# Gate and token-number loads of the expert block pipeline moved from the sync queue to the GpSimd queue

A Trainium2 kernel in raw Bass, reviewed for correctness before it was run.

## The reference

~~~python
import numpy as np
import jax
import jax.numpy as jnp
def _softmax(x, axis=-1):
    return jax.nn.softmax(x, axis=axis)
def _gelu(x):
    return jax.nn.gelu(x, approximate=True)
def _silu(x):
    return jax.nn.silu(x)
def _sigmoid(x):
    return jax.nn.sigmoid(x)
def _layernorm(x, axis=-1, eps=1e-05):
    m = jnp.mean(x, axis=axis, keepdims=True)
    v = jnp.var(x, axis=axis, keepdims=True)
    return (x - m) / jnp.sqrt(v + eps)
def _scatter_add(tgt, idx, src, axis=0):
    return tgt.at[idx].add(src)
def _segment_sum(src, seg, n):
    return jax.ops.segment_sum(src, seg, n)
kernel_name = 'mk_xattn_ffn_d1_seqx_r4_f3a2e8'
def setup_inputs(seed: int=0):
    np.random.seed(seed)
    _w = jnp.asarray
    def _rec_inputs():
        import jax
        import jax.numpy as jnp
        _rk = jax.random.key(seed)
        x = 7.22e-05 + 1 * jax.random.normal(jax.random.fold_in(_rk, 1), (8, 256, 256), jnp.float32)
        _lenS = 256 - jax.random.randint(jax.random.fold_in(_rk, 7), (8,), 0, max(1, 256 // 4) + 1, jnp.int32)
        _lenS2 = 256 - jax.random.randint(jax.random.fold_in(_rk, 8), (8,), 0, max(1, 256 // 4) + 1, jnp.int32)
        _ctx_1024P = jax.random.normal(jax.random.fold_in(_rk, 11), (8, 16, 256), jnp.float32)
        _ctx_1024c = jax.random.dirichlet(jax.random.fold_in(_rk, 511), 0.3 * jnp.ones((16,), jnp.float32), (8, 256))
        _ctx_1024t = jnp.einsum('bsk,bkd->bsd', _ctx_1024c, _ctx_1024P)
        _ctx_1024t = _ctx_1024t * jax.lax.rsqrt(jnp.mean(jnp.square(_ctx_1024t)) + 1e-12) * 0.953939
        ctx_1024 = 4.13588e-05 + 0.999923 * (_ctx_1024t + 0.3 * jax.random.normal(jax.random.fold_in(_rk, 611), (8, 256, 256), jnp.float32))
        _validS = jnp.arange(256)[None, :] < _lenS[:, None]
        _validS2 = jnp.arange(256)[None, :] < _lenS2[:, None]
        _causal = jnp.tril(jnp.ones((256, 256), dtype=bool))
        mask_Bx1x1xS2_fk0 = jnp.where(jnp.broadcast_to(_validS2[:, None, None, :], (8, 1, 1, 256)), 0.0, 1.0).astype(jnp.float32)
        return (x, ctx_1024, mask_Bx1x1xS2_fk0)
    x, ctx_1024, mask_Bx1x1xS2_fk0 = _rec_inputs()
    def _L0_xattn_setup():
        import jax, jax.numpy as jnp
        import numpy as np
        NUM_HEADS = 16
        MODEL_DIM = 256
        DEPTH = MODEL_DIM // NUM_HEADS
        def _split_heads(x):
            B, S, _ = x.shape
            return x.reshape(B, S, NUM_HEADS, DEPTH).transpose(0, 2, 1, 3)
        key = jax.random.key(seed)
        ks = jax.random.split(key, 12)
        B, S, D = (4, 512, MODEL_DIM)
        scale = 1.0 / np.sqrt(D)
        inp = {'query': jax.random.normal(ks[0], (B, S, D), jnp.float32), 'key': jax.random.normal(ks[1], (B, S, D), jnp.float32), 'value': jax.random.normal(ks[2], (B, S, D), jnp.float32), 'mask': jax.random.randint(ks[3], (B, 1, 1, S), 0, 2).astype(jnp.float32), 'Wq': jax.random.normal(ks[4], (D, D), jnp.float32) * scale, 'bq': jnp.zeros((D,), jnp.float32), 'Wk': jax.random.normal(ks[5], (D, D), jnp.float32) * scale, 'bk': jnp.zeros((D,), jnp.float32), 'Wv': jax.random.normal(ks[6], (D, D), jnp.float32) * scale, 'bv': jnp.zeros((D,), jnp.float32), 'Wo': jax.random.normal(ks[7], (D, D), jnp.float32) * scale, 'bo': jnp.zeros((D,), jnp.float32)}
        return inp
    _L0_xattn_all = _L0_xattn_setup()
    _L0_xattn_in = {k: v for k, v in _L0_xattn_all.items() if k in ('Wq', 'bq', 'Wk', 'bk', 'Wv', 'bv', 'Wo', 'bo')}
    del _L0_xattn_all
    def _L0_ffn_setup():
        import jax, jax.numpy as jnp
        import numpy as np
        N_EMBD = 256
        N_EXP = 8
        TOP_K = 2
        CAPACITY = 1024
        D_FF = 3 * N_EMBD
        key = jax.random.key(seed)
        k1, k2, k3, k4 = jax.random.split(key, 4)
        x = jax.random.normal(k1, (8, 512, N_EMBD), dtype=jnp.float32)
        w_gate = jax.random.normal(k2, (N_EMBD, N_EXP), dtype=jnp.float32) * 0.02
        c_fc = jax.random.normal(k3, (N_EXP, N_EMBD, D_FF), dtype=jnp.float32) * 0.02
        c_proj = jax.random.normal(k4, (N_EXP, D_FF // 2, N_EMBD), dtype=jnp.float32) * 0.02
        return {'x': x, 'w_gate': w_gate, 'c_fc': c_fc, 'c_proj': c_proj}
    _L0_ffn_all = _L0_ffn_setup()
    _L0_ffn_in = {k: v for k, v in _L0_ffn_all.items() if k in ('w_gate', 'c_fc', 'c_proj')}
    del _L0_ffn_all
    return {'x': x, 'ctx_1024': ctx_1024, 'mask_Bx1x1xS2_fk0': mask_Bx1x1xS2_fk0, 'L0_xattn_Wq': _L0_xattn_in['Wq'], 'L0_xattn_bq': _L0_xattn_in['bq'], 'L0_xattn_Wk': _L0_xattn_in['Wk'], 'L0_xattn_bk': _L0_xattn_in['bk'], 'L0_xattn_Wv': _L0_xattn_in['Wv'], 'L0_xattn_bv': _L0_xattn_in['bv'], 'L0_xattn_Wo': _L0_xattn_in['Wo'], 'L0_xattn_bo': _L0_xattn_in['bo'], 'L0_ffn_w_gate': _L0_ffn_in['w_gate'], 'L0_ffn_c_fc': _L0_ffn_in['c_fc'], 'L0_ffn_c_proj': _L0_ffn_in['c_proj']}
def reference(x, ctx_1024, mask_Bx1x1xS2_fk0, L0_xattn_Wq, L0_xattn_bq, L0_xattn_Wk, L0_xattn_bk, L0_xattn_Wv, L0_xattn_bv, L0_xattn_Wo, L0_xattn_bo, L0_ffn_w_gate, L0_ffn_c_fc, L0_ffn_c_proj):
    import jax
    import jax.numpy as jnp
    def _L0_xattn_ref(query, key, value, mask, Wq, bq, Wk, bk, Wv, bv, Wo, bo):
        import jax, jax.numpy as jnp
        import numpy as np
        NUM_HEADS = 16
        MODEL_DIM = 256
        DEPTH = MODEL_DIM // NUM_HEADS
        def _split_heads(x):
            B, S, _ = x.shape
            return x.reshape(B, S, NUM_HEADS, DEPTH).transpose(0, 2, 1, 3)
        q = _split_heads(query @ Wq + bq)
        k = _split_heads(key @ Wk + bk)
        v = _split_heads(value @ Wv + bv)
        logits = jnp.einsum('bhqd,bhkd->bhqk', q, k) / jnp.sqrt(jnp.float32(DEPTH))
        logits = logits + mask * -1000000000.0
        attn = jax.nn.softmax(logits, axis=-1)
        ctx = jnp.einsum('bhqk,bhkd->bhqd', attn, v)
        B, H, Sq, d = ctx.shape
        concat = ctx.transpose(0, 2, 1, 3).reshape(B, Sq, H * d)
        return concat @ Wo + bo
    def _L0_ffn_ref(x, w_gate, c_fc, c_proj):
        import jax, jax.numpy as jnp
        import numpy as np
        N_EMBD = 256
        N_EXP = 8
        TOP_K = 2
        CAPACITY = 1024
        D_FF = 3 * N_EMBD
        B, T, d = x.shape
        N = B * T
        xf = x.reshape(N, d)
        scores = jax.nn.softmax(xf @ w_gate, axis=-1)
        weights, idx = jax.lax.top_k(scores, TOP_K)
        flat_e = idx.reshape(-1)
        tok = jnp.repeat(jnp.arange(N), TOP_K)
        oh = jax.nn.one_hot(flat_e, N_EXP, dtype=jnp.int32)
        pos = (jnp.cumsum(oh, axis=0) * oh).sum(-1) - 1
        valid = pos < CAPACITY
        pos_c = jnp.where(valid, pos, 0)
        vmask = valid.astype(x.dtype)[:, None]
        exp_x = jnp.zeros((N_EXP, CAPACITY, d), x.dtype)
        exp_x = exp_x.at[flat_e, pos_c].add(xf[tok] * vmask)
        h = jnp.einsum('ecd,edf->ecf', exp_x, c_fc)
        a, g = jnp.split(h, 2, axis=-1)
        h = jax.nn.silu(a) * g
        exp_out = jnp.einsum('ecf,efd->ecd', h, c_proj)
        gathered = exp_out[flat_e, pos_c]
        w = weights.reshape(-1)[:, None] * vmask
        out = (gathered * w).reshape(N, TOP_K, d).sum(axis=1)
        return out.reshape(B, T, d)
    x = x + _L0_xattn_ref(_layernorm(x, axis=-1), ctx_1024, ctx_1024, mask_Bx1x1xS2_fk0, L0_xattn_Wq, L0_xattn_bq, L0_xattn_Wk, L0_xattn_bk, L0_xattn_Wv, L0_xattn_bv, L0_xattn_Wo, L0_xattn_bo)
    x = x + _L0_ffn_ref(_layernorm(x, axis=-1), L0_ffn_w_gate, L0_ffn_c_fc, L0_ffn_c_proj)
    return x
_drawn_inputs = setup_inputs
def setup_inputs(seed=0):
    import zlib
    import numpy as np
    out = dict(_drawn_inputs(seed))
    spreads = {'L0_xattn_bq': (0.0, 0.386),
     'L0_xattn_bk': (0.0, 0.8),
     'L0_xattn_bv': (0.0, 0.1),
     'L0_xattn_bo': (0.0, 0.1)}
    factors = {'L0_ffn_w_gate': 8.0, 'L0_ffn_c_fc': 8.0, 'L0_ffn_c_proj': 8.0}
    for name, (base, spread) in spreads.items():
        noise = np.random.default_rng([zlib.crc32(name.encode()), seed]).standard_normal(out[name].shape)
        drawn = base * np.exp(spread * noise) if base else spread * noise
        out[name] = jnp.asarray(drawn.astype(out[name].dtype))
    for name, factor in factors.items():
        out[name] = (out[name] * factor).astype(out[name].dtype)
    return out
~~~

## The kernel before

This version passed the check below.

Parts that the change does not touch are left out, as marked.

~~~python
from contextlib import ExitStack
import numpy as np
import concourse.bass as bass
from concourse import mybir
F32 = mybir.dt.float32
BF16 = mybir.dt.bfloat16
U32 = mybir.dt.uint32
I32 = mybir.dt.int32
ALU = mybir.AluOpType
ACT = mybir.ActivationFunctionType
AX = mybir.AxisListType
P = 128
B, S, D, H = 8, 256, 256, 16
DH = D // H
E, TOPK, CAP = 8, 2, 1024
FF = 384
NT = B * S // P
TB = S // P
KC = D // P
FC = FF // P
UNITS = 16
NPROB = 4
EPS = 1e-5
MASK_BIG = -1e9
RW = D + 2
PAD_TOK = B * S
XROWS = E * CAP + 3 * P
SLOT_LOST = 1 << 17
MAXPAIR = (B * S * TOPK // P + E - 1 + 1) // 2
MAXBLK = 2 * MAXPAIR + 2
LATE = 4
PADS = 15
AHEAD = 8
KNOWN = B - 2
PEELED = AHEAD
RESTBLK = MAXBLK - AHEAD
MATCH_K = (0, 1, 0)
MATCH_Q = (1, 0, 0)
ROWS3 = 3 * DH
KQ_LOADS = 9
R_MASK = 6 * DH
R_MAX = R_MASK + 3
R_END = R_MAX + 3
AT = {
# ... lines 45 to 48 left out
    "copy rows": 10, "max rows 0": 11, "max rows 1": 4, "gate exps": 13,
    "split 0": 7, "split 1": 0, "slots": 2, "stats1": 1, "product 0": 10, "product 1": 2,
    "residual": 6, "normalize2": 8, "choice": 12, "gates": 15, "table": 2,
    "start of 1": 7,
    "values": 2,
}
MISC_PLAN = (("PF", -2), ("NM1", 0), ("WO", -1), ("V", 1), ("NM0", 1), ("X2", -1), ("LG", -1))
PROJECTION = ("CT", "XT", "K", "Q")
ITERATIONS = range(-2, B + 1)
# ... lines 58 to 63 left out
def misc_at(it, unit):
# ... lines 65 to 70 left out
    if it == B - 1 and unit == AT["CNT"]:
        pieces.append(("CNT", KNOWN))
    if it == B and unit == UNITS - 1:
        pieces.append(("PF", B - 1))
    return pieces
MISC_ORDER = [piece for it in ITERATIONS for u in range(UNITS) for piece in misc_at(it, u)] + [("CNT", B)]
MISC_NO = {piece: k for k, piece in enumerate(MISC_ORDER)}
def by_chunk(ap):
    return ap.rearrange("p (c t) -> p c t", c=KC)
def later(t, least):
    return not isinstance(t, int) or t >= least
def program(nc, x, ctx_in, mask, Wq, bq, Wk, bk, Wv, bv, Wo, bo, w_gate, c_fc, c_proj, out):
# ... lines 83 to 86 left out
    slots = nc.dram_tensor("slots", (XROWS, RW), F32, kind="Internal").ap()
    mparts_d = nc.dram_tensor("mparts_d", (B, 3, S), BF16, kind="Internal").ap()
    kparts_d = [nc.dram_tensor(f"kparts_d{i}", (KC, P, 3, S), BF16, kind="Internal").ap() for i in range(2)]
    qparts_d = [nc.dram_tensor(f"qparts_d{i}", (KC, P, 3, S), BF16, kind="Internal").ap() for i in range(2)]
    with ExitStack() as es:
        def sb(name, shape, dt=F32):
            return es.enter_context(nc.sbuf_tensor(name, shape, dt))
        def sem(name):
            return es.enter_context(nc.semaphore(name))
        bank = [es.enter_context(nc.psum_tensor(f"bank{i}", [P, 512], F32)) for i in range(8)]
        MXB, STB, AVB, MISC = bank[0:2], bank[2:4], bank[4:6], bank[6:8]
        X = sb("X", [P, NT, D])
        C = sb("C", [P, 3 * TB, D])
# ... lines 100 to 103 left out
        QS = wf[:, (E - LATE) * KC * 2 * FF:].bitcast(BF16).rearrange("p (r h s) -> p r h s", r=3, h=H)
# ... lines 105 to 115 left out
        tok_no = sb("tok_no", [P, NT], U32)
        pad_row = sb("pad_row", [P, RW])
        mparts = sb("mparts", [B, 3, S], BF16)
        bn1 = sb("bn1", [P, TB, 6]); mv1 = sb("mv1", [P, 2, TB, 2]); rs1 = sb("rs1", [P, 2, TB])
        bn2 = sb("bn2", [P, TB, 6]); mv2 = sb("mv2", [P, 2, TB, 2]); rs2 = sb("rs2", [P, 2, TB])
        XN = sb("XN", [P, 2, TB, D])
        CTt = sb("CTt", [P, 2, KC, S]); XTt = sb("XTt", [P, 2, KC, S])
        KF = sb("KF", [P, 2, KC * S]); QF = sb("QF", [P, 2, KC * S])
        KREST = sb("KREST", [P, KC * S]); QREST = sb("QREST", [P, KC * S])
        KP = sb("KP", [P, KC, 3, S], BF16); QP = sb("QP", [P, KC, 3, S], BF16)
        KS = sb("KS", [P, 3, H, S], BF16)
        VA = sb("VA", [P, 2, TB, H, 32])
        PR = sb("PR", [P, NPROB, 512])
        NEG = sb("NEG", [P, 2, TB, H]); NR = sb("NR", [P, TB, 8])
        NMS = sb("NMS", [P, 2, TB, 3, 8], BF16); NMT = sb("NMT", [24, 2, S], BF16)
        AVT = sb("AVT", [P, 16, 32])
        RSUM = sb("RSUM", [P, 16]); AVN = sb("AVN", [P, 16, 2, DH])
        ON = sb("ON", [P, 512])
        R = sb("R", [P, 2, TB, TOPK, RW])
        X2T = sb("X2T", [P, KC, S])
        ls = sb("ls", [P, TB, E]); ex = sb("ex", [P, TB, E])
        sm = sb("sm", [P, TB]); rsm = sb("rsm", [P, TB])
        top = sb("top", [P, TB, 8]); topi = sb("topi", [P, TB, 8], U32); topf = sb("topf", [P, TB, TOPK])
        oh = sb("oh", [P, TB, TOPK, E]); sel = sb("sel", [P, 2, TB, E], BF16)
        chosen = sb("chosen", [P, B + 1, TB, E], BF16)
        ohp = sb("ohp", [P, TB, TOPK, E]); pos = sb("pos", [P, TB, TOPK])
        lost = sb("lost", [P, TB, TOPK]); slotf = sb("slotf", [P, TB, TOPK])
        slot = sb("slot", [P, 2, TB, TOPK], U32)
        cnt = sb("cnt", [P, E]); cmp8 = sb("cmp8", [P, E, E]); nblk = sb("nblk", [P, E])
        cum8 = sb("cum8", [P, E, E]); incl = sb("incl", [P, E])
# ... lines 146 to 149 left out
        pcmp = sb("pcmp", [P, RESTBLK // 2]); pcnt = sb("pcnt", [P, 1])
        table = sb("table", [P, 3, MAXBLK], I32); npairs = sb("npairs", [P, 2], I32)
        XG = sb("XG", [P, 2, D])
        GG = sb("GG", [P, 2, 2])
        LE = sb("LE", [P, RESTBLK * E]); LEB = sb("LEB", [P, RESTBLK * E])
        MASKBUF = PR[0:B, 0:3, 0:S]
# ... lines 156 to 158 left out
        XTG = XN[:, :, 0, :].rearrange("p u (k t) -> p u k t", k=KC)
        SG, HM = KF[:, :, 0:FF], QF[:, :, 0:FF]
        HT = XTt[:].rearrange("p u c s -> p u (c s)")[:, :, 0:FF].rearrange("p u (c t) -> p u c t", c=FC)
        Y = CTt[:, :, 0, :]
# ... lines 163 to 194 left out
        ex_ready = sem("ex_ready"); sel_ready = sem("sel_ready"); chosen_ready = sem("chosen_ready"); gates_ready = sem("gates_ready")
        pos_read = sem("pos_read"); slot_ready = sem("slot_ready"); scattered = [sem("scattered0"), sem("scattered1")]
        we_in = sem("we_in"); numbers_ready = sem("numbers_ready")
        table_ready = sem("table_ready"); ahead_ready = sem("ahead_ready"); rest_ready = sem("rest_ready"); cnt_read = sem("cnt_read")
        xg_in = [sem("xg_in0"), sem("xg_in1")]
        gg_in = [sem("gg_in0"), sem("gg_in1")]
        tx_ready = sem("tx_ready"); txe_ready = sem("txe_ready")
        ha_ready = sem("ha_ready"); h_ready = sem("h_ready"); sg_ready = sem("sg_ready"); hm_ready = sem("hm_ready")
        ht_ready = sem("ht_ready"); hte_ready = sem("hte_ready")
        y_ready = sem("y_ready"); ys_ready = sem("ys_ready"); added = sem("added")
        EVACUATED = {"CT": ct_ready, "XT": xt_ready, "K": kf_ready, "Q": qf_ready, "V": v_ready,
                     "NM0": nmt_ready[0], "NM1": nmt_ready[1], "WO": xmid_ready, "X2": x2t_ready,
# ... lines 207 to 211 left out
        CONST_IDENT = 2
        CONST_ALL = 13
        DVE_CONSTS = 10
# ... lines 215 to 240 left out
        def _(sp):
# ... lines 242 to 277 left out
                late_after[e] = max(n for n in range(B) if n % 3 in places)
            for it in ITERATIONS[:-1]:
                if it == -1:
                    load_rest()
                if 3 <= it + 3 < B:
                    load_context(it + 3)
                for n, _ in projected(it):
                    if n >= 3:
                        sp.wait_ge(st_ready, UNITS * (n - 2))
                    if n < 3:
                        sp.wait_ge(qs_ones, n + 1)
                        sp.wait_ge(ks_ones, n + 1)
                    if n == 0:
                        sp.wait_ge(mask_out, 16)
                    sp.dma_start(KS[R_MASK:R_MAX, n % 3, :, :],
                                 mparts_d[n].unsqueeze(1).broadcast_to([3, H, S])).then_inc(kq_in[n % 3], 16)
                    for parts, ready, back, dram in ((KP, kp_ready, kd_out, kparts_d), (QP, qp_ready, qd_out, qparts_d)):
                        sp.wait_ge(ready, n + 1)
                        if n >= 2:
                            sp.wait_ge(kq_in[(n - 2) % 3], KQ_LOADS * 16 * ((n - 2) // 3 + 1))
                        sp.dma_start(dram[n % 2].rearrange("c p j t -> p c (j t)"),
                                     parts[:].rearrange("p c j t -> p c (j t)")).then_inc(back[n % 2], 16)
                    for dst, own, other, match, back, dram in ((KS, ROWS3, 0, MATCH_K, kd_out, kparts_d),
                                                               (QS, 0, ROWS3, MATCH_Q, qd_out, qparts_d)):
                        sp.wait_ge(back[n % 2], 16 * (n // 2 + 1))
                        sp.dma_start(dst[own:own + ROWS3, n % 3, :, :],
                                     dram[n % 2].rearrange("c (h d) j t -> (d j) (c h) t", d=DH)).then_inc(kq_in[n % 3], 16)
                        for j in range(3):
                            sp.dma_start(dst[other + j:other + ROWS3:3, n % 3, :, :],
                                         dram[n % 2][:, :, match[j]].rearrange("c (h d) t -> d (c h) t", d=DH)).then_inc(kq_in[n % 3], 16)
                if 0 <= it - 1:
                    sp.wait_ge(xmid_ready, it)
                    sp.dma_start(out_t[it - 1], X[:, TB * (it - 1):TB * it, :]).then_inc(out_stored[it - 1 >= KNOWN], 16)
                if 0 <= it < B:
                    if it < E - LATE:
                        load_up(it)
                    for e in range(E - LATE, E):
                        if late_after[e] == it - 1:
                            sp.wait_ge(st_ready, UNITS * it)
                            load_up(e)
                    sp.dma_start(wp[:, it * FC * D:(it + 1) * FC * D].rearrange("p (k d) -> p k d", k=FC),
                                 c_proj[it].rearrange("(k p) d -> p k d", p=P)).then_inc(we_in, 16)
            def load_block(t, u):
                if later(t, 2):
                    sp.wait_ge(tx_ready, t - 1)
                row = sp.value_load(table[0:1, 0, bass.ds(t, 1)], min_val=0, max_val=XROWS - P)
                sp.dma_start(XG[:, u, :], slots[bass.ds(row, P), 0:D]).then_inc(xg_in[u], 16)
            def load_gates(t, u):
                if later(t, 2):
                    sp.wait_ge(added, (t - 1) * 16)
                row = sp.value_load(table[0:1, 0, bass.ds(t, 1)], min_val=0, max_val=XROWS - P)
                sp.dma_start(GG[:, u, :], slots[bass.ds(row, P), D:RW]).then_inc(gg_in[u], 16)
            sp.wait_ge(ahead_ready, 1)
            for i in range(2):
                sp.wait_ge(scattered[i], 16 * TB * TOPK * (KNOWN // 2))
            load_block(0, 0)
            load_block(1, 1)
            load_gates(0, 0)
            load_gates(1, 1)
            sp.wait_ge(st_ready, UNITS * B)
            for e in range(E - LATE, E):
                if late_after[e] == B - 1:
                    load_up(e)
            sp.wait_ge(xmid_ready, B)
            sp.dma_start(out_t[B - 1], X[:, TB * (B - 1):TB * B, :]).then_inc(out_stored[1], 16)
            for t in range(2, AHEAD):
                load_block(t, t % 2)
                if t >= 4:
                    load_gates(t - 2, t % 2)
            sp.wait_ge(table_ready, 1)
            for i in range(2):
                sp.wait_ge(scattered[i], 16 * TB * TOPK * (B // 2))
            pairs = sp.value_load(npairs[0:1, 0:1], min_val=8, max_val=MAXPAIR)
            for t in range(PEELED, PEELED + 2):
                load_block(t, t % 2)
                load_gates(t - 2, t % 2)
            with sp.Fori(0, pairs - PEELED // 2) as i:
                for u in range(2):
                    load_block(2 * i + PEELED + 2 + u, u)
                    load_gates(2 * i + PEELED + u, u)
            sp.wait_ge(out_stored[0], 16 * KNOWN)
            sp.wait_ge(out_stored[1], 16 * (B - KNOWN))
        @block.gpsimd
        def _(pool):
            def const(ins):
                ins.then_inc(const_step, 1)
                const.n += 1
                pool.wait_ge(const_step, const.n)
            const.n = 0
            const(pool.memset(ident[:], 0.0))
            const(pool.affine_select(out=ident[:], in_=ident[:], compare_op=ALU.not_equal, fill=1.0,
                                     base=0, pattern=[[-1, P]], channel_multiplier=1))
            const(pool.memset(ones[:], 1.0))
            const(pool.affine_select(out=before[:], in_=ones[:], compare_op=ALU.is_gt, fill=0.0,
                                     base=0, pattern=[[1, P]], channel_multiplier=-1))
            const(pool.memset(mhalf[:], -0.5))
            const(pool.iota(iota_i[:, 0:E], [[1, E]], base=0, channel_multiplier=0))
            const(pool.iota(iota_i[:, 8:72], [[0, E], [P, E]], base=0, channel_multiplier=0))
            const(pool.iota(iota_i[:, 72:136], [[1, E], [-1, E]], base=0, channel_multiplier=0))
            const(pool.iota(iota_i[:, 136:136 + RESTBLK], [[1, RESTBLK]], base=0, channel_multiplier=0))
            const(pool.iota(iota_i[:, 192:192 + RESTBLK // 2], [[2, RESTBLK // 2]], base=0, channel_multiplier=0))
            const(pool.iota(tok_no[:], [[P, NT]], base=0, channel_multiplier=1))
            const(pool.memset(pad_row[:, 0:D + 1], 0.0))
            const(pool.iota(pad_row[:, D + 1:D + 2].bitcast(U32), [[0, 1]], base=PAD_TOK, channel_multiplier=0))
            assert const.n == CONST_ALL
            def layernorm1(n):
                q = n % 2
                pool.wait_ge(stats1, TB * (n + 1))
                pool.tensor_scalar(rs1[:, q, :], mv1[:, q, :, 1], EPS, None, ALU.add).then_inc(var1_ready, 1)
                pool.wait_ge(var1_ready, n + 1)
                pool.tensor_tensor(rs1[:, q, :], rs1[:, q, :], mhalf[:], ALU.pow).then_inc(rs1_ready, 1)
            def add_output_bias(n):
                pool.wait_ge(bias_ready, 1)
                pool.wait_ge(xn_ready, TB * (n + 1))
                xs = X[:, TB * n:TB * (n + 1), :]
                pool.tensor_tensor(xs, xs, bob[:].unsqueeze(1).broadcast_to([P, TB, D]), ALU.add).then_inc(xb_ready, 1)
            def layernorm2(n):
                q = n % 2
                pool.wait_ge(stats2, TB * (n + 1))
                pool.tensor_scalar(rs2[:, q, :], mv2[:, q, :, 1], EPS, None, ALU.add).then_inc(var2_ready, 1)
                pool.wait_ge(var2_ready, n + 1)
                pool.tensor_tensor(rs2[:, q, :], rs2[:, q, :], mhalf[:], ALU.pow).then_inc(rs2_ready, 1)
            def scatter(n):
                q = n % 2
                if n == 0:
                    pool.wait_ge(slots_padded, 16 * PADS)
                if n >= 2:
                    pool.wait_ge(scattered[q], 16 * TB * TOPK * (n // 2))
                pool.tensor_copy(R[:].bitcast(U32)[:, q, :, :, D + 1],
                                 tok_no[:, TB * n:TB * (n + 1)].unsqueeze(2).broadcast_to([P, TB, TOPK])).then_inc(numbers_ready, 1)
                pool.wait_ge(numbers_ready, n + 1)
                pool.wait_ge(gates_ready, n + 1)
                pool.wait_ge(rows_copied, n + 1)
                pool.wait_ge(slot_ready, n + 1)
                for t in range(TB):
                    for k in range(TOPK):
                        pool.indirect_dma_start(
                            slots, bass.IndirectOffsetOnAxis(ap=slot[:, q, t, k:k + 1], axis=0),
                            R[:, q, t, k, :], None, bounds_check=E * CAP - 1, oob_is_err=False).then_inc(scattered[q], 16)
            def ones_rows(slot_no):
                two = float(np.array([0x3F803F80], np.uint32).view(np.float32)[0])
                if slot_no == 0:
                    pool.wait_ge(rs1_ready, 1)
                elif slot_no == 1:
                    pool.wait_ge(xn_ready, 2 * TB)
                for dst, done in ((KS, ks_ones), (QS, qs_ones)):
                    pool.memset(dst[R_MASK:P, slot_no].rearrange("p h s -> p (h s)").bitcast(F32), two).then_inc(done, 1)
                    pool.wait_ge(done, slot_no + 1)
            layernorm1(0)
            ones_rows(0)
            for it in ITERATIONS[:-1]:
                if it == -2:
                    layernorm1(1)
                    normalize1(pool, 1)
                for n, _ in projected(it):
                    if n >= 2:
                        split(pool, n)
                    else:
                        ones_rows(n + 1)
                if it >= B - 2:
                    scatter(it - 2)
                if 0 <= it - 1:
                    layernorm2(it - 1)
                if 2 <= it < B - 2:
                    scatter(it - 2)
                if 2 <= it + 3 < B:
                    layernorm1(it + 3)
                    normalize1(pool, it + 3)
                if 0 <= it < B:
                    add_output_bias(it)
            scatter(B - 2)
            layernorm2(B - 1)
            no_row, last_row = pool.alloc_register("no_row"), pool.alloc_register("last_row")
            pool.reg_mov(no_row, 0)
            def add_block(t, u):
                pool.wait_ge(ys_ready, t + 1)
                if later(t, 1):
                    pool.wait_ge(added, t * 16)
                pool.reg_add(last_row, no_row, B * S - 1)
                pool.indirect_dma_start(out_rows, bass.IndirectOffsetOnAxis(ap=GG[:, u, 1:2].bitcast(U32), axis=0), Y[:, u, :], None,
                                        bounds_check=last_row, oob_is_err=False,
                                        compute_op=ALU.add).then_inc(added, 16)
            pool.wait_ge(out_stored[0], 16 * KNOWN)
            add_block(0, 0)
            scatter(B - 1)
            for t in range(1, PEELED):
                add_block(t, t % 2)
            pool.wait_ge(out_stored[1], 16 * (B - KNOWN))
            pool.wait_ge(table_ready, 1)
            pairs = pool.value_load(npairs[0:1, 0:1], min_val=8, max_val=MAXPAIR)
            with pool.Fori(0, pairs - PEELED // 2) as i:
                for u in range(2):
                    add_block(2 * i + PEELED + u, u)
            pool.wait_ge(added, pairs * 32)
        @block.scalar
        def _(act):
            act.wait_ge(const_step, CONST_ALL)
            def evacuate(kind, n):
                wait_misc(act, kind, n)
                src = misc_bank(kind, n)
                q = n % 2
                if kind in ("CT", "XT"):
                    dst, ready = (CTt, ct_ready) if kind == "CT" else (XTt, xt_ready)
                    if n >= 2:
                        wait_misc(act, "V" if kind == "CT" else "Q", n - 2)
                    act.activation(dst[:, q].rearrange("p c s -> p (c s)"), src[:], ACT.Copy).then_inc(ready, 1)
                elif kind in ("K", "Q"):
                    dst, bias, scale, done, ready = ((KF, bkc, 1.0, kp_ready, kf_ready) if kind == "K" else
                                                     (QF, bq4, 0.25, qp_ready, qf_ready))
                    if n >= 2:
                        act.wait_ge(done, n - 1)
                    if n == 0 and kind == "K":
                        act.wait_ge(wkv_in, 48)
                    if n == 0 and kind == "Q":
                        act.wait_ge(dve_const, DVE_CONSTS)
                    for c in range(KC):
                        ins = act.activation(dst[:, q, c * S:(c + 1) * S], src[:, c * S:(c + 1) * S], ACT.Identity,
                                             bias=bias[:, c:c + 1], scale=scale)
                    ins.then_inc(ready, 1)
                    parts, copied, first_ready = (KP, kd_out, kp0_ready) if kind == "K" else (QP, qd_out, qp0_ready)
                    act.wait_ge(ready, n + 1)
                    if n >= 1:
                        act.wait_ge(copied[1 - q], 16 * ((n + 1) // 2))
                    act.activation(parts[:, :, 0, :], by_chunk(dst[:, q, :]), ACT.Copy).then_inc(first_ready, 1)
                elif kind in ("NM0", "NM1"):
                    half = int(kind[2])
                    if n >= 1:
                        act.wait_ge(nm_in[half], 48 * n)
                    act.activation(NMT[:, half, :], src[0:24, 0:S // 2].bitcast(BF16), ACT.Copy).then_inc(nmt_ready[half], 1)
                elif kind == "V":
                    if n >= 2:
                        act.wait_ge(av_done, UNITS * (n - 1))
                    act.activation(VA[:, n % 2, :, :, 0:DH], src[:].rearrange("p (t h d) -> p t h d", t=TB, d=DH),
                                   ACT.Copy).then_inc(v_ready, 1)
                elif kind == "X2":
                    if n >= 1:
                        wait_misc(act, "LG", n - 1)
                    act.activation(X2T[:].rearrange("p c s -> p (c s)"), src[:], ACT.Copy).then_inc(x2t_ready, 1)
            def max_rows(n, half):
                act.wait_ge(nmt_ready[half], n + 1)
                if n >= 3:
# ... lines 519 to 529 left out
            def copy_rows(n):
                q = n % 2
                act.wait_ge(rows_ready, TB * (n + 1))
                if n >= 2:
                    act.wait_ge(scattered[q], 16 * TB * TOPK * (n // 2))
                act.activation(R[:, q, :, 1, 0:D], R[:, q, :, 0, 0:D], ACT.Copy).then_inc(rows_copied, 1)
            pad_rows = slots.rearrange("(n p) f -> p n f", p=P)
            def pad_slots(k):
                a, b = XROWS // P * k // PADS, XROWS // P * (k + 1) // PADS
                act.dma_start(pad_rows[:, a:b], pad_row[:].unsqueeze(1).broadcast_to([P, b - a, RW])).then_inc(slots_padded, 16)
            def exponentials(n, u):
                s = UNITS * n + u
# ... lines 542 to 571 left out
            def silu(t, u):
                act.wait_ge(ha_ready, t + 1)
                if later(t, 2):
                    act.wait_ge(hm_ready, t - 1)
                act.activation(SG[:, u, :], bank[2 + 2 * u][:, 0:FF], ACT.Silu).then_inc(sg_ready, 1)
            def hidden_copy(t, u):
                act.wait_ge(ht_ready, t + 1)
                if later(t, 2):
                    act.wait_ge(y_ready, t - 1)
                act.activation(HT[:, u].rearrange("p c t -> p (c t)"), bank[1][:, 0:FF], ACT.Copy).then_inc(hte_ready, 1)
# ... lines 582 to 589 left out
            silu(1, 1)
            for t in range(2, PEELED):
                step(t, t % 2)
            act.wait_ge(table_ready, 1)
            pairs = act.value_load(npairs[0:1, 0:1], min_val=8, max_val=MAXPAIR)
            last = act.value_load(npairs[0:1, 1:2], min_val=14, max_val=2 * MAXPAIR - 2) + 1
            with act.Fori(0, pairs - PEELED // 2) as i:
                for u in range(2):
                    step(2 * i + PEELED + u, u)
            hidden_copy(last, 1)
        @block.tensor
        def _(pe):
# ... lines 602 to 743 left out
            def turn_rows(t, u):
                pe.wait_ge(xg_in[u], (t - u) * 8 + 16)
                if later(t, 1):
                    pe.wait_ge(txe_ready, t)
                for k in range(KC):
# ... lines 749 to 752 left out
            def at(register, largest):
                return pe.snap(register, min_val=0, max_val=largest)
            def load_up_at(t):
                pe.reg_load(up_at, table[0:1, 1, bass.ds(t, 1)])
            def load_down_at(t, u):
                pe.reg_load(down_at[u], table[0:1, 2, bass.ds(t, 1)])
            def hidden(t, u):
                off = at(up_at, (E - 1) * KC * 2 * FF)
                pe.wait_ge(txe_ready, t + 1)
                if later(t, 2):
                    pe.wait_ge(hm_ready, t - 1)
                for g in range(2):
                    if g == 1 and later(t, 2):
                        pe.wait_ge(ys_ready, t - 1)
                    for k in range(KC):
                        ins = pe.matmul(bank[2 + 2 * u + g][:, 0:FF], XTG[:, u, k, :],
                                        wf[:, bass.ds(off + (k * 2 + g) * FF, FF)],
                                        start=k == 0, stop=k == KC - 1)
                    ins.then_inc(h_ready if g else ha_ready, 1)
                load_up_at(t + 1)
                load_down_at(t, u)
            def turn_hidden(t, u):
                pe.wait_ge(hm_ready, t + 1)
                if later(t, 1):
                    pe.wait_ge(hte_ready, t)
                for c in range(FC):
                    ins = pe.transpose(bank[1][:, c * P:(c + 1) * P], HM[:, u, c * P:(c + 1) * P], ident[:])
                ins.then_inc(ht_ready, 1)
            def down(t, u):
                off = at(down_at[u], (E - 1) * FC * D)
                pe.wait_ge(hte_ready, t + 1)
                for c in range(FC):
                    ins = pe.matmul(bank[3 + 2 * u][:, 0:D], HT[:, u, c, :], wp[:, bass.ds(off + c * D, D)],
                                    start=c == 0, stop=c == FC - 1)
                ins.then_inc(y_ready, 1)
# ... lines 788 to 797 left out
            misc("WO", B - 1)
            pe.wait_ge(ahead_ready, 1)
            pe.wait_ge(we_in, 32 * E)
            pe.wait_ge(exp_done, UNITS * B)
# ... lines 802 to 816 left out
            down(1, 1)
            for t in range(3, PEELED):
                step(t, t % 2)
            pe.wait_ge(table_ready, 1)
            pairs = pe.value_load(npairs[0:1, 0:1], min_val=8, max_val=MAXPAIR)
            last = pe.value_load(npairs[0:1, 1:2], min_val=14, max_val=2 * MAXPAIR - 2) + 1
            with pe.Fori(0, pairs - PEELED // 2) as i:
                for u in range(2):
                    step(2 * i + PEELED + u, u)
            turn_hidden(last, 1)
            down(last, 1)
        @block.vector
        def _(dve):
# ... lines 830 to 904 left out
            def normalize2(n):
                q = n % 2
                dve.wait_ge(rs2_ready, n + 1)
                if n >= 2:
                    dve.wait_ge(scattered[q], 16 * TB * TOPK * (n // 2))
                for t in range(TB):
                    dve.tensor_scalar(R[:, q, t, 0, 0:D], X[:, TB * n + t, :], mv2[:, q, t, 0:1], rs2[:, q, t:t + 1],
# ... lines 912 to 923 left out
            def route_choice(n):
# ... lines 925 to 936 left out
                dve.wait_ge(lg_ready, TB * (n + 1))
                link(dve.tensor_copy(topf[:], topi[:, :, 0:TOPK]))
                link(dve.tensor_tensor(oh[:], topf[:].unsqueeze(3).broadcast_to([P, TB, TOPK, E]),
                                       expert_no[:].unsqueeze(1).unsqueeze(1).broadcast_to([P, TB, TOPK, E]), ALU.is_equal))
                if n >= 2:
                    wait_misc(dve, "PF", n - 2)
# ... lines 943 to 947 left out
            def route_gates(n):
# ... lines 949 to 954 left out
                if n >= 2:
                    dve.wait_ge(scattered[q], 16 * TB * TOPK * (n // 2))
                dve.tensor_tensor(R[:, q, :, :, D], ex[:, :, 0:TOPK], rsm[:].unsqueeze(2).broadcast_to([P, TB, TOPK]),
                                  ALU.mult).then_inc(gates_ready, 1)
            def route_slots(n):
                q = n % 2
                wait_misc(dve, "PF", n)
                earlier = misc_bank("PF", n)[:, 0:TB * E].rearrange("p (t e) -> p t e", e=E)
                dve.tensor_tensor(ohp[:], earlier.unsqueeze(2).broadcast_to([P, TB, TOPK, E]), oh[:], ALU.mult).then_inc(pos_read, 1)
                dve.wait_ge(pos_read, n + 1)
                link(dve.tensor_reduce(pos[:], ohp[:], AX.X, ALU.add))
# ... lines 966 to 972 left out
            def blocks_table(incl, weight, first, n, extra, done):
# ... lines 974 to 985 left out
                link(dve.tensor_scalar(bcl[:, 0:n], bexp[:, 0:n], float(E - 1), None, ALU.min))
                link(dve.tensor_scalar(table[:, 0, first:first + n], at, float(P), None, ALU.mult))
                link(dve.tensor_scalar(table[:, 1, first:first + n], bcl[:, 0:n], float(KC * 2 * FF), None, ALU.mult))
                dve.tensor_scalar(table[:, 2, first:first + n], bcl[:, 0:n], float(FC * D), None, ALU.mult).then_inc(done, 1)
            def ahead_table():
                link(dve.memset(taken[:], 0.0))
                wait_misc(dve, "CNT", KNOWN)
                dve.tensor_scalar(cnt[:], misc_bank("CNT", KNOWN)[:, 0:E], float(CAP), float(1 - P), ALU.min, ALU.add).then_inc(cnt_read, 1)
                dve.wait_ge(cnt_read, 1)
                link(dve.tensor_tensor(cmp8[:], cnt[:].unsqueeze(2).broadcast_to([P, E, E]), blk_lim[:], ALU.is_gt))
                link(dve.tensor_reduce(full[:], cmp8[:], AX.X, ALU.add))
                running(incl[:], full[:])
                link(dve.tensor_tensor(before8[:], incl[:], full[:], ALU.subtract))
                link(dve.tensor_scalar(taken_incl[:], incl[:], float(AHEAD), None, ALU.min))
                link(dve.tensor_scalar(taken_excl[:], before8[:], float(AHEAD), None, ALU.min))
                link(dve.tensor_tensor(taken[:, 0:E], taken_incl[:], taken_excl[:], ALU.subtract))
                blocks_table(taken_incl[:], taken[:, 0:E], 0, AHEAD, None, ahead_ready)
            def rest_counts():
                wait_misc(dve, "CNT", B)
# ... lines 1005 to 1011 left out
            def rest_table():
                blocks_table(incl[:], weight8[:], AHEAD, RESTBLK, taken[:, 0:1], rest_ready)
            def rest_pairs():
                dve.wait_ge(rest_ready, 1)
                link(dve.tensor_scalar(pcmp[:], pair_lim[:], incl[:, E - 1:E], None, ALU.is_lt))
                link(dve.tensor_reduce(pcnt[:], pcmp[:], AX.X, ALU.add))
                link(dve.tensor_scalar(npairs[:, 0:1], pcnt[:], float(AHEAD // 2), None, ALU.add))
                dve.tensor_scalar(npairs[:, 1:2], pcnt[:], 2.0, float(AHEAD - 2), ALU.mult, ALU.add).then_inc(table_ready, 1)
                dve.wait_ge(table_ready, 1)
            for it in ITERATIONS[:-1]:
                if it == -1:
                    split(dve, 0)
                    split(dve, 1)
                for u in range(UNITS):
                    if 0 <= it + 1 < B:
                        reduce_max(it + 1, u)
                    if u == AT["split 1"] and 0 <= it < B:
                        split_max(it, 1)
                    if u == AT["slots"] and 0 <= it - 2:
                        route_slots(it - 2)
                    if u == AT["stats1"] and 1 <= it + 3 < B:
# ... lines 1033 to 1049 left out
                    if u == (AT["LG of the last"] + 1 if it == B - 1 else AT["gates"]) and 0 <= it - 1:
                        route_gates(it - 1)
                    if u == AT["table"] and it == B - 1:
                        ahead_table()
            def rows_copy(t, u):
                dve.wait_ge(tx_ready, t + 1)
                if later(t, 2):
                    dve.wait_ge(h_ready, t - 1)
                dve.tensor_copy(XTG[:, u].rearrange("p k t -> p (k t)"), bank[0][:, 0:D]).then_inc(txe_ready, 1)
            def gated(t, u):
                dve.wait_ge(sg_ready, t + 1)
                dve.wait_ge(h_ready, t + 1)
                if later(t, 2):
                    dve.wait_ge(ht_ready, t - 1)
                dve.tensor_tensor(HM[:, u, :], bank[3 + 2 * u][:, 0:FF], SG[:, u, :], ALU.mult).then_inc(hm_ready, 1)
            def weigh(t, u):
                dve.wait_ge(y_ready, t + 1)
                dve.wait_ge(gg_in[u], (t - u) * 8 + 16)
                if later(t, 2):
                    dve.wait_ge(added, (t - 1) * 16)
                dve.tensor_scalar(Y[:, u, :], bank[3 + 2 * u][:, 0:D], GG[:, u, 0:1], None, ALU.mult).then_inc(ys_ready, 1)
            def step(t, u):
                gated(t, u)
# ... lines 1073 to 1090 left out
            rest_pairs()
            for t in range(5, PEELED):
                step(t, t % 2)
            pairs = dve.value_load(npairs[0:1, 0:1], min_val=8, max_val=MAXPAIR)
            last = dve.value_load(npairs[0:1, 1:2], min_val=14, max_val=2 * MAXPAIR - 2) + 1
            with dve.Fori(0, pairs - PEELED // 2) as i:
                for u in range(2):
                    step(2 * i + PEELED + u, u)
            weigh(last, 1)
INPUTS = ["x", "ctx_1024", "mask_Bx1x1xS2_fk0", "L0_xattn_Wq", "L0_xattn_bq", "L0_xattn_Wk", "L0_xattn_bk",
          "L0_xattn_Wv", "L0_xattn_bv", "L0_xattn_Wo", "L0_xattn_bo", "L0_ffn_w_gate", "L0_ffn_c_fc", "L0_ffn_c_proj"]
def kernel(**inputs):
# ... lines 1103 to 1106 left out
    for name in INPUTS:
        a = np.ascontiguousarray(inputs[name])
        arrays[f"in_{name}"] = a
        args.append(nc.dram_tensor(f"in_{name}", a.shape, mybir.dt.from_np(a.dtype), kind="ExternalInput").ap())
    out = nc.dram_tensor("out_0", (B, S, D), F32, kind="ExternalOutput").ap()
# ... lines 1112 to 1115 left out
~~~

## The change

Each 128-row expert block needs two columns from `slots`, the gate and the token number, in the double-buffered tile `GG`. The change issues these small loads from the GpSimd engine, next to the accumulating scatter `add_block` that consumes them. Because `add_block(t)` already waits for block t-1 to be added, the load for block t+1 can follow it with no wait of its own. Of the block loads the sync queue then carries only row loads, and it no longer stalls on `added`.

~~~diff
--- before.py
+++ after.py
@@ -321,41 +321,30 @@
                 if later(t, 2):
                     sp.wait_ge(tx_ready, t - 1)
                 row = sp.value_load(table[0:1, 0, bass.ds(t, 1)], min_val=0, max_val=XROWS - P)
                 sp.dma_start(XG[:, u, :], slots[bass.ds(row, P), 0:D]).then_inc(xg_in[u], 16)
-            def load_gates(t, u):
-                if later(t, 2):
-                    sp.wait_ge(added, (t - 1) * 16)
-                row = sp.value_load(table[0:1, 0, bass.ds(t, 1)], min_val=0, max_val=XROWS - P)
-                sp.dma_start(GG[:, u, :], slots[bass.ds(row, P), D:RW]).then_inc(gg_in[u], 16)
             sp.wait_ge(ahead_ready, 1)
             for i in range(2):
                 sp.wait_ge(scattered[i], 16 * TB * TOPK * (KNOWN // 2))
             load_block(0, 0)
             load_block(1, 1)
-            load_gates(0, 0)
-            load_gates(1, 1)
             sp.wait_ge(st_ready, UNITS * B)
             for e in range(E - LATE, E):
                 if late_after[e] == B - 1:
                     load_up(e)
             sp.wait_ge(xmid_ready, B)
             sp.dma_start(out_t[B - 1], X[:, TB * (B - 1):TB * B, :]).then_inc(out_stored[1], 16)
             for t in range(2, AHEAD):
                 load_block(t, t % 2)
-                if t >= 4:
-                    load_gates(t - 2, t % 2)
             sp.wait_ge(table_ready, 1)
             for i in range(2):
                 sp.wait_ge(scattered[i], 16 * TB * TOPK * (B // 2))
             pairs = sp.value_load(npairs[0:1, 0:1], min_val=8, max_val=MAXPAIR)
             for t in range(PEELED, PEELED + 2):
                 load_block(t, t % 2)
-                load_gates(t - 2, t % 2)
             with sp.Fori(0, pairs - PEELED // 2) as i:
                 for u in range(2):
                     load_block(2 * i + PEELED + 2 + u, u)
-                    load_gates(2 * i + PEELED + u, u)
             sp.wait_ge(out_stored[0], 16 * KNOWN)
             sp.wait_ge(out_stored[1], 16 * (B - KNOWN))
         @block.gpsimd
         def _(pool):
@@ -448,27 +437,40 @@
             scatter(B - 2)
             layernorm2(B - 1)
             no_row, last_row = pool.alloc_register("no_row"), pool.alloc_register("last_row")
             pool.reg_mov(no_row, 0)
+            def load_gates(t, u):
+                row = pool.value_load(table[0:1, 0, bass.ds(t, 1)], min_val=0, max_val=XROWS - P)
+                pool.dma_start(GG[:, u, :], slots[bass.ds(row, P), D:RW]).then_inc(gg_in[u], 16)
             def add_block(t, u):
                 pool.wait_ge(ys_ready, t + 1)
                 if later(t, 1):
                     pool.wait_ge(added, t * 16)
                 pool.reg_add(last_row, no_row, B * S - 1)
                 pool.indirect_dma_start(out_rows, bass.IndirectOffsetOnAxis(ap=GG[:, u, 1:2].bitcast(U32), axis=0), Y[:, u, :], None,
                                         bounds_check=last_row, oob_is_err=False,
                                         compute_op=ALU.add).then_inc(added, 16)
+            pool.wait_ge(ahead_ready, 1)
+            for i in range(2):
+                pool.wait_ge(scattered[i], 16 * TB * TOPK * (KNOWN // 2))
+            load_gates(0, 0)
+            load_gates(1, 1)
             pool.wait_ge(out_stored[0], 16 * KNOWN)
             add_block(0, 0)
             scatter(B - 1)
             for t in range(1, PEELED):
                 add_block(t, t % 2)
+                if t + 1 == AHEAD:
+                    pool.wait_ge(table_ready, 1)
+                    for i in range(2):
+                        pool.wait_ge(scattered[i], 16 * TB * TOPK * (B // 2))
+                load_gates(t + 1, (t + 1) % 2)
             pool.wait_ge(out_stored[1], 16 * (B - KNOWN))
-            pool.wait_ge(table_ready, 1)
             pairs = pool.value_load(npairs[0:1, 0:1], min_val=8, max_val=MAXPAIR)
             with pool.Fori(0, pairs - PEELED // 2) as i:
                 for u in range(2):
                     add_block(2 * i + PEELED + u, u)
+                    load_gates(2 * i + PEELED + 1 + u, 1 - u)
             pool.wait_ge(added, pairs * 32)
         @block.scalar
         def _(act):
             act.wait_ge(const_step, CONST_ALL)
~~~

## The check

The check is the build for the chip, then a run in the instruction-level simulator with its race detector on. The run must end, and the outputs must be finite and agree with the reference within bounds. The ways it can end:

A. it passes
B. a data race: two accesses to the same memory (SBUF, PSUM or DRAM) that nothing orders, a PSUM bank conflict among them
C. a semaphore race: a wait that different increments can meet, or an increment or clear that is not ordered with a wait and can change what the wait sees
D. deadlock or hang: instructions wait on each other for ever, whether the build finds the cycle, the simulator stops, or the run times out
E. NaN or inf turns up in an output or on the way
F. wrong values: finite, but they differ from the reference by more than the check allows
G. a read of memory that was never written or still holds another tile's data, or an access out of bounds
H. the build refuses the kernel: no space, an operand or instruction that the hardware rules do not allow, or a check of the builder such as low-precision accumulation
I. the chip stops the program with an error

## The review, before the run

**GG reuse (highest risk).** `load_gates` lost its wait on `added`, so the order must come from its position.
- In the peeled loop, `load_gates(t + 1, (t + 1) % 2)` overwrites the half used by block t-1.
- Two readers used that half: `weigh(t-1)` on VectorE and the offsets of `add_block(t-1)`.
- Just before the load, `add_block(t)` waits `ys_ready >= t+1`, which covers `weigh(t-1)`, and `added >= t*16`, which is completion of `add_block(t-1)`.
- Both readers are closed. For t=1, `load_gates(2, 0)` follows `added >= 16`.
- The Fori body has the same shape: `add_block(8+2i, 0)` then `load_gates(9+2i, 1)`, and `add_block(9+2i, 1)` then `load_gates(10+2i, 0)`. `later()` returns True for a register `t`, so the waits are emitted.

**Load before use.** Pool never waits on `gg_in`. `weigh(t)` does, and Pool then waits for its `ys_ready`, so the DMA write precedes the indirect read transitively, as before.

**`gg_in` counts.** `weigh` waits for `(t-u)*8+16`.
- On half 0, blocks 0, 2, 4, 6, 8 give 16, 32, 48, 64, 80, and the wait at t=8 is 80.
- On half 1, t=9 also waits for 80, after loads 1, 3, 5, 7, 9.
- Only one load per half is in flight, because the next load needs the previous block's add. No wait can be met by a wrong increment.

**Last trip.** The loop now issues one extra load, t = 2*pairs on half 0.
- The table has `MAXBLK = 2*MAXPAIR+2` columns, and `load_block` already reads row 2*pairs, so the index and row are legal.
- Half 0 was last used by block 2*pairs-2, whose add was waited for. `weigh(last, 1)` uses half 1.
- Nobody consumes the extra increment. The row loads already run past the last block in the same way.

**Table and slots.** Columns 0 to 7 are read after `ahead_ready`. Column 8 and beyond are read after `table_ready`, waited when `t + 1 == AHEAD`, at t=7. `npairs` is read after that same wait.
- `scattered >= 192` precedes blocks 0 to 7. These hold only full blocks of the six known batches.
- `scattered >= 256` (16·4·4) precedes block 8.
- The wait for 192 on `scattered[0]` is already met, since `scatter(6)` waited for it.
- Reads of early blocks beside scatters 6 and 7 touch other rows. The row loads already ran beside those scatters.

**Deadlock (least trusted place).** Pool is in order, so gate loads now sit behind scatters.
- Gates 0 and 1 follow `scatter(B-2)` and `layernorm2(B-1)`. `weigh(0)` must therefore come after `route_slots(B-2)` and the last statistics on VectorE.
- `load_gates(2)` follows `add_block(1)`, which follows `scatter(B-1)`. So `route_slots(B-1)` must now precede `weigh(2)`. Previously it only had to precede `weigh(3)`, through `added >= 32`.
- The VectorE tail that decides this is not shown. The visible ends suggest `weigh(2)` is in step 3, with the table pieces between later steps. Pool placing `scatter(B-1)` between blocks 0 and 1 suggests `route_slots(B-1)` comes near step 2.
- `table_ready` comes from `rest_pairs()`, before VectorE step 5. It needs nothing after `add_block(7)`, so the wait at t=7 closes no cycle.
- `ahead_ready` is set inside the main loop at `it == B-1`, earlier than the tail.

**Sync engine.** The removed `added` waits protected only `GG`. `load_block` keeps its own `tx_ready` wait for `XG`.

**Build.** The source slice and the `[P, 2]` destination are unchanged, with 8 contiguous bytes per row and no cast. The Trainium skill's DMA page allows plain DMAs from GpSimd. Pool already uses `value_load`, and about a dozen new loads are fewer than the sync engine carried.

**Numerics.** The same bytes reach the same operands, and the order of accumulation is unchanged.

Chances: A 85, B 3, C 2, D 6, E 0.5, F 1, G 0.5, H 1.5, I 0.5.

Forecast: A.

## The result

The version failed with a semaphore race.

~~~text
SemaphoreRace: The program ends on core 0 but no engine of the core is ordered after these semaphore increments. Wait for each on core 0 before the program ends (a plain Pool drain also waits for Pool's own DMAs):
  semaphore $196 xg_in1: SP (I-491) (incremented it to 320)
~~~

## The repair

A later version passed the same check. Against the failing version:

~~~diff
--- before.py
+++ after.py
@@ -338,18 +338,20 @@
             sp.wait_ge(table_ready, 1)
             for i in range(2):
                 sp.wait_ge(scattered[i], 16 * TB * TOPK * (B // 2))
             pairs = sp.value_load(npairs[0:1, 0:1], min_val=8, max_val=MAXPAIR)
             for t in range(PEELED, PEELED + 2):
                 load_block(t, t % 2)
             with sp.Fori(0, pairs - PEELED // 2) as i:
                 for u in range(2):
                     load_block(2 * i + PEELED + 2 + u, u)
+            for u in range(2):
+                sp.wait_ge(xg_in[u], pairs * 16 + 16)
             sp.wait_ge(out_stored[0], 16 * KNOWN)
             sp.wait_ge(out_stored[1], 16 * (B - KNOWN))
         @block.gpsimd
         def _(pool):
             def const(ins):
                 ins.then_inc(const_step, 1)
                 const.n += 1
                 pool.wait_ge(const_step, const.n)
             const.n = 0
@@ -464,18 +466,19 @@
                     for i in range(2):
                         pool.wait_ge(scattered[i], 16 * TB * TOPK * (B // 2))
                 load_gates(t + 1, (t + 1) % 2)
             pool.wait_ge(out_stored[1], 16 * (B - KNOWN))
             pairs = pool.value_load(npairs[0:1, 0:1], min_val=8, max_val=MAXPAIR)
             with pool.Fori(0, pairs - PEELED // 2) as i:
                 for u in range(2):
                     add_block(2 * i + PEELED + u, u)
                     load_gates(2 * i + PEELED + 1 + u, 1 - u)
+            pool.wait_ge(gg_in[0], pairs * 16 + 16)
             pool.wait_ge(added, pairs * 32)
         @block.scalar
         def _(act):
             act.wait_ge(const_step, CONST_ALL)
             def evacuate(kind, n):
                 wait_misc(act, kind, n)
                 src = misc_bank(kind, n)
                 q = n % 2
                 if kind in ("CT", "XT"):
~~~

## Which parts matter

Each of these was run through the same check:

- only the part of the repair at lines 347 to 347 (from `sp.wait_ge(out_stored[0], 16 * KNOWN)`) of the failing version: passed the check
- only the part of the repair at lines 473 to 473 (from `pool.wait_ge(added, pairs * 32)`) of the failing version: failed with a semaphore race, as before

## Why

**Which increment.** The message names `xg_in1`, raised to 320 by SP. `load_block(t, u)` adds 16 to `xg_in[u]`, so 320 is the twentieth load on half 1.

Half 1 takes t = 1, 3, 5 and so on. SP peels t up to `PEELED + 1` = 9. Its loop then issues `load_block(2 * i + PEELED + 2 + u, u)` for i up to `pairs - 5`, which ends at t = 2·pairs + 1. That makes pairs + 1 loads on half 1, so pairs = 19 in this run. The increment to 320 belongs to t = 39, in the last trip (i = 14, u = 1).

**Who waits for it.** The only visible wait on `xg_in` is in `turn_rows`: `pe.wait_ge(xg_in[u], (t - u) * 8 + 16)`. A value of 320 on half 1 needs t = 39.

The last real block is `last` = 2·pairs − 1 = 37, and after the PE loop only `turn_hidden(last, 1)` and `down(last, 1)` follow. PE's `step` is left out. If it turns the rows of block t + 1, its last turn is t = 38, which waits for 320 on half 0. That fits the message, which names `xg_in1` and not `xg_in0`. No engine waits for t = 39. SP's tail waits only for `out_stored`.

**Why the earlier version passed.** Its SP loop had the same surplus row load. It then issued `load_gates(2 * i + PEELED + u, u)`. In the last trip with u = 1, that put the gate load of block 37 on SP behind the row load of block 39.

`weigh(last, 1)` on VectorE waits `gg_in[1]` for (37 − 1)·8 + 16 = 304, which is exactly that gate load. VectorE was therefore ordered after a later SP DMA, and through it after the row load. The Trainium skill's page "DMA: Bandwidth & Descriptors" says that a semaphore increment lands only after every earlier write from that SDMA engine. Both loads span 128 partitions, so both use all 16 engines.

That the checker credits this order is inferred from the earlier pass; its rule is not shown. The change moved the gate loads to Pool, and nothing after the row load on SP is awaited any more.

**What the repair does.** At the end of SP's program it adds:

`for u in range(2):`
`    sp.wait_ge(xg_in[u], pairs * 16 + 16)`

With pairs = 19 this is 320 on each half, the exact final count. This part alone passed. It is a real cure: SP now stays until the surplus load has landed. The surplus load itself remains.

By the count above only u = 1 is needed. A wait on `xg_in[1]` alone was not run.

The other line, `pool.wait_ge(gg_in[0], pairs * 16 + 16)`, failed alone as before, and the check passes without it. It covers Pool's surplus gate load, t = 2·pairs = 38 on half 0. That load is issued after `add_block(37)`, so `pool.wait_ge(added, pairs * 32)` does not cover it. The message says that a plain Pool drain also waits for Pool's own DMAs, which would explain why `gg_in0` is not listed. Whether the program ends with such a drain is not shown.

## On a chip

The output would not be wrong on this count, since by the code no visible engine reads the rows of block 39. What could happen is that the program ends while that load is still writing `XG` and raising `xg_in1`, which could disturb whatever uses that memory or semaphore next; the load is issued once block 37's rows are turned, so much work follows it and it would probably have landed. This rests on the code alone, and no chip run is shown.

## The review in hindsight

The review gave C a chance of 2 and forecast A. The step that went wrong is under "Last trip": "Nobody consumes the extra increment. The row loads already run past the last block in the same way." It had found the new surplus gate load and the older surplus row loads, and took the overrun as harmless because the row loads already overran in the earlier version, which passed. It did not ask what ordered the end of the program after them.

The second slip is an omission beside "The removed `added` waits protected only `GG`." The runs do not contradict that sentence, but it weighs the waits that left SP and not the loads that left with them. In the diff the deleted line `load_gates(2 * i + PEELED + u, u)` stands directly after `load_block(2 * i + PEELED + 2 + u, u)`, and `weigh(last, 1)` waits for it. With it gone, SP's program ends with row loads and two waits on `out_stored`.

Counting the last `xg_in` values against `turn_rows` and SP's tail would have raised the question before any run. Its counts for `gg_in`, the reuse of `GG` and the deadlock paths are not contradicted by the runs.

## What to carry to other kernels

When a DMA is moved off a queue, ask which earlier DMAs on that queue were taken to be finished only because someone waited for the moved one. Sharing a queue does not by itself give that order on the chip: a later DMA's semaphore says nothing about an earlier DMA's writes on SDMA engines that the later one does not use. A software pipeline that loads past its last block can leave a final increment without a consumer, so for each DMA semaphore compare the last value reached with the last value waited for, and where the first is higher and nothing else that is waited for shows that DMA finished (the message names a plain Pool drain for Pool's own DMAs), wait for it before the program ends. That a prefetch overran safely in the earlier version proves nothing once its neighbours on the queue have changed.
